# A change to a kernel

A Trainium2 kernel in raw Bass. Each change is traced through the code before it is run; then its result is given, and at the end why.

## The inputs

The reference program's inputs, by name, type and shape:

~~~text
x: float32 [2, 256, 512]
ctx_4096: float32 [2, 512, 512]
L0_attn_norm_w: float32 [512]
L0_attn_in_proj_w: float32 [18560, 512]
L0_attn_conv_w: float32 [10240, 4]
L0_attn_conv_b: float32 [10240]
L0_attn_dt_bias: float32 [128]
L0_attn_A_log: float32 [128]
L0_attn_Dp: float32 [128]
L0_attn_gnorm_w: float32 [8192]
L0_attn_out_proj_w: float32 [512, 8192]
L0_xattn_x1_scale: float32 [1]
L0_xattn_x1_zp: float32 [1]
L0_xattn_x2_scale: float32 [1]
L0_xattn_x2_zp: float32 [1]
L0_ffn_up: float32 [16, 32, 128]
L0_ffn_down: float32 [16, 128, 32]
L0_ffn_perm: int32 [512]
~~~

## The kernel

This version passes the check below. Parts that the changes do not touch are left out, as marked.

~~~python
from contextlib import ExitStack
import concourse.bass as bass
from concourse import mybir
F32 = mybir.dt.float32
F32R = mybir.dt.float32r
BF16 = mybir.dt.bfloat16
I32 = mybir.dt.int32
ALU = mybir.AluOpType
ACT = mybir.ActivationFunctionType
P = 128
BATCH, SEQ, D = 2, 256, 512
TOK = BATCH * SEQ
TT = TOK // P
DK = D // P
GROUPS, HEADS, HD = 8, 128, 64
# ... lines 16 to 18 left out
CT = GC // P
STEPS = GROUPS * CT
TAPS = 4
PAR = TAPS + 1
NIN = 2 + 2 * CT
NCONV = 2 + CT
LEAD = 1
LEAD_CONV = 2
EARLY = 6
EPS = 1e-5
W_RING, RAW_RING = 6, 6
WO_RING, RAWO_RING = 4, 2
E_RING = 4
MASKED = -1e30
CTX = 512
# ... lines 34 to 40 stand in the diff
FIRST_LOADED, FIRST_CAST = 14, 13
def wait(eng, sem, value):
# ... lines 43 to 47 left out
def is_last(n):
    return isinstance(n, int) and n == GROUPS - 1
# ... lines 50 to 55 left out
def step_tiles(n, t):
# ... lines 57 to 61 left out
    back = (n, ("g", t - 1)) if t else (n - 1, ("g", CT - 1))
# ... lines 63 to 94 left out
def lagged(n, t, lag):
    return (n, t - lag) if t >= lag else (n - 1, t - lag + CT)
# ... lines 97 to 102 stand in the diff
        def psum(name, shape):
            return ctx.enter_context(nc.psum_tensor(name, shape, F32))
        def sem(name):
            return ctx.enter_context(nc.semaphore(name))
        res = sb("res", [P, TT, D])
        h_hi = sb("h_hi", [P, DK, TOK], F32R)
        h_lo = sb("h_lo", [P, DK, TOK], F32R)
        raw = sb("raw", [P, RAW_RING, DK * P])
        w_hi = sb("w_hi", [P, W_RING, DK * P], F32R)
        w_lo = sb("w_lo", [P, W_RING, DK * P], F32R)
        rawo = sb("rawo", [P, RAWO_RING, D])
        wo_hi = sb("wo_hi", [P, WO_RING, D], F32R)
        wo_lo = sb("wo_lo", [P, WO_RING, D], F32R)
# ... lines 116 to 124 left out
        z_hi = sb("z_hi", [P, 4, TOK], F32R)
        z_lo = sb("z_lo", [P, 4, TOK], F32R)
        sq = sb("sq", [P, TOK])
        sqsum = sb("sqsum", [P, TOK])
        ident_b = sb("ident_b", [P, P], BF16)
        ident = sb("ident", [P, P])
        ones = sb("ones", [P, 1])
# ... lines 132 to 145 left out
        half = sb("half", [P, 2, TT])
        stats = sb("stats", [P, TT, 6])
        mv = sb("mv", [P, TT, 2])
        rstd = sb("rstd", [P, TT])
# ... lines 150 to 153 left out
        qs = sb("qs", [P, 4])
        qd = sb("qd", [P, 8])
# ... lines 156 to 170 stand in the diff
        ps_y = psum("ps_y", [P, 512])
        ps_t = psum("ps_t", [P, 512])
# ... lines 173 to 176 left out
        s_raw = [sem(f"raw_loaded{i}") for i in range(RAW_RING)]
# ... lines 178 to 183 left out
        s_olo = sem("wo_lo_done")
# ... lines 185 to 187 left out
        s_taps = sem("taps_done")
# ... lines 189 to 191 left out
        s_gate = sem("gate_done")
        s_t = sem("turn_ready")
        s_tf = sem("turn_free")
# ... lines 195 to 201 left out
        s_z1 = sem("y_free")
        s_z = sem("z_done")
        s_zhi = sem("z_hi_done")
        s_zlo = sem("z_lo_done")
        s_sq = sem("square_done")
        s_sqs = sem("square_sum_done")
        s_ss = sem("token_sum_ready")
        s_ms = sem("mean_square_done")
        s_r = sem("rms_done")
        s_ou = sem("wo_used")
        s_oin = sem("out_half_ready")
        s_of = sem("out_added")
# ... lines 214 to 216 left out
        s_v = sem("vector_step")
# ... lines 218 to 234 left out
        s_perm = sem("perm_loaded")
        s_pk = sem("perm_kept")
# ... lines 237 to 240 left out
        s_q2 = sem("context_quantised")
        s_ffw = sem("ffn_loaded")
        s_tp = sem("take_put_ready")
        s_uph = sem("up_hi_done")
        s_upl = sem("up_lo_done")
        s_cq = sem("q2_sums_ready")
        s_cr = sem("q2_sums_kept")
        s_ev = sem("variance_ready")
# ... lines 249 to 276 stand in the diff
        sp_e, sp_w, sp_v, sp_a = (gate[:, i, :] for i in range(4))
        sp_c, sp_l = e_flat[:, 4, :], e_flat[:, 5, :]
        dt_h, acs = z[:, 0, :], z[:, 1, :]
        one_row, sp_r, r1 = sq[:, :], sqsum[:, :], e_flat[:, 6, :]
        perm_row_i = perm_row[:, :].bitcast(I32)
        wdt_raw = rawo[:, 0, :]
        dt_slot = WO_RING - 1
        e1 = e_flat[:, 0:TT, :]
        q1 = e_flat[:, 4:6, :].rearrange("p a n -> p (a n)").bitcast(BF16).rearrange("p (t d) -> p t d", t=TT)
# ... lines 286 to 298 stand in the diff
            return ps_o[:, t, :]
        def feature_bank(k):
            return (ps_in[:, 0, :], ps_in[:, 1, :], ps_y[:, :], ps_t[:, :])[k]
# ... lines 302 to 324 left out
        def _(sp):
# ... lines 326 to 379 left out
            sp.wait_ge(s_acs, 16 * 3)
            load_rows(0, 0)
            sp.wait_ge(s_rows[0], 16)
            load_rows(0, 1)
            load_first(12, 13)
            sp.wait_ge(s_rows[1], 16)
# ... lines 386 to 395 left out
            sp.dma_start(perm_row_i, perm.partition_broadcast(P)).then_inc(s_perm, 16)
            sp.dma_start(perm_col_i[:, :], perm_by_part).then_inc(s_perm, 16)
# ... lines 398 to 400 left out
                step(GROUPS - 1, t)
            load_out(GROUPS - 1, CT - 1)
# ... lines 403 to 418 stand in the diff
            pool.affine_select(out=sel[:, :], in_=sel[:, :], compare_op=ALU.is_ge, fill=0.0, base=0,
                               pattern=[[1, P]], channel_multiplier=-HD).then_inc(s_pp, 1)
# ... lines 421 to 427 left out
            for k, two in enumerate((slice(0, 2), slice(2, 4))):
                pool.wait_ge(s_var, 2 * k + 2)
                pool.tensor_tensor(rstds[:, :, two], rstds[:, :, two], half[:, :, two], ALU.pow).then_inc(s_rst, 1)
            pool.wait_ge(s_pa, 1)
            pool.wait_ge(s_nt, TT)
            pool.tensor_tensor(wo_lo[:, dt_slot, :], wdt_raw, wo_hi[:, dt_slot, :].bitcast(F32),
                               ALU.subtract).then_inc(s_dtw, 1)
            def split(j, slot):
                pool.wait_ge(s_hi, j + 1)
                wait(pool, s_in, j - W_RING + 1)
                pool.tensor_tensor(w_lo[:, slot, :], raw[:, slot, :], w_hi[:, slot, :].bitcast(F32),
                                   ALU.subtract).then_inc(s_lo, 1)
# ... lines 440 to 510 left out
            last_m = GROUPS - 1
# ... lines 512 to 514 left out
            split_out(last_m, CT - 2)
            add_square(last_m, CT - 2)
            split_out(last_m, CT - 1)
# ... lines 518 to 526 stand in the diff
                act.wait_ge(s_raw[slot], loaded)
                wait(act, s_in, j - W_RING + 1)
                act.activation(w_hi[:, slot, :], raw[:, slot, :], ACT.Copy).then_inc(s_hi, 1)
            def cast_in(n, tile):
                cast(tile_index(n, tile), w_slot(n, tile), raw_count(n, tile))
            def cast_out(m, q):
                act.wait_ge(s_rawo[q % RAWO_RING], (CT // RAWO_RING * 16) * m + 16 * (q // RAWO_RING + 1))
                wait(act, s_ou, CT * m + q - WO_RING + 1)
                act.activation(wo_hi[:, q % WO_RING, :], rawo[:, q % RAWO_RING, :], ACT.Copy).then_inc(s_ohi, 1)
            def tap0(n, tile):
# ... lines 537 to 539 left out
                if tile[0] == "h":
                    wait(act, s_z1, CT * n + tile[1] - 3)
                else:
                    act.wait_ge(s_sc, 2 * n + 2)
                at = param_slot(tile) * PAR
                act.activation(conv_dst(tile), in_bank(n, tile), ACT.Identity, scale=curc[:, at + 3:at + 4],
                               bias=curc[:, at + 4:at + 5]).then_inc(s_tap0, 1)
            def tanh_of(c, order, dst):
                act.wait_ge(s_taps, c + 1)
# ... lines 549 to 552 left out
            def tap0_first(tile):
                act.wait_ge(s_in, tile_index(0, tile) + 1)
                par, at = conv_par_of(tile)
                act.activation(conv_dst(tile), in_bank(0, tile), ACT.Identity, scale=par[:, at + 3:at + 4],
                               bias=par[:, at + 4:at + 5]).then_inc(s_tap0, 1)
            def gate_tanh(m, q):
                act.wait_ge(s_in, tile_index(m, ("g", q)) + 1)
                wait(act, s_gate, CT * m + q)
                act.activation(gth[:, :], in_bank(m, ("g", q)), ACT.Tanh, scale=0.5).then_inc(s_gth, 1)
            def exps(m, q):
# ... lines 563 to 566 left out
                for late in (0, 1):
                    for hh in range(2):
                        for b in range(BATCH):
                            h = 2 * q + hh
                            a = e[:, q % E_RING, hh, 2, b, :] if late else e[:, q % E_RING, hh, 0:2, b, :]
                            last = act.activation(a, a, ACT.Exp, bias=nag[:, 2 * b + late, h:h + 1])
                    last.then_inc(s_exp, 1)
            def start_residual(k):
# ... lines 575 to 591 stand in the diff
                act.activation(craw[:, c % C_RING, :], craw[:, c % C_RING, :], ACT.Relu, scale=qd[:, 1:2], bias=qs[:, 3:4])\
                   .then_inc(s_cs, 1)
            def context_keep(c):
                act.wait_ge(s_cc, c + 1)
                act.activation(q2[:, c, :], craw[:, c % C_RING, :], ACT.Identity, bias=offset[:, :]).then_inc(s_q2, 1)
            def dt_softplus():
                act.wait_ge(s_dt, 1)
                act.activation(sp_a, ps_y[:, :], ACT.Abs, bias=hcol[:, 0:1]).then_inc(s_dta, 1)
                act.wait_ge(s_dta, 1)
                act.activation(sp_e, sp_a, ACT.Exp, scale=-1.0).then_inc(s_dta, 1)
                act.wait_ge(s_dta, 2)
                act.activation(sp_l, sp_e, ACT.Ln, bias=1.0).then_inc(s_dta, 1)
                act.wait_ge(s_dta, 3)
                act.activation(sp_r, sp_l, ACT.Exp, scale=-1.0).then_inc(s_dta, 1)
# ... lines 606 to 612 left out
            def scores_kept():
                act.wait_ge(s_sc, 1)
                src = ps_t[:, :].rearrange("p (b k i) -> p b k i", b=BATCH, k=2)
# ... lines 616 to 619 left out
                act.activation(gm[:, 2, :, :].rearrange("p b i -> p (b i)"), ps_y[:, 0:BATCH * P], ACT.Copy,
                               scale=0.25).then_inc(s_gm, 1)
# ... lines 622 to 695 left out
            last_m = GROUPS - 1
            gate_tanh(last_m, CT - 2)
            exps(last_m, CT - 1)
            context_keep(CT - 1)
            cast_out(last_m, CT - 2)
# ... lines 701 to 707 stand in the diff
            act.preload_act_table(ACT.Gelu)
            def norm_scale(t):
# ... lines 710 to 734 stand in the diff
        @block.vector
        def _(dve):
            chain = [0]
            def step_of(ins):
                chain[0] += 1
                ins.then_inc(s_v, 1)
                dve.wait_ge(s_v, chain[0])
# ... lines 742 to 744 left out
            for k, pair in enumerate(((0, 1), (2, 3))):
                two = slice(pair[0], pair[1] + 1)
                for t in pair:
                    dve.wait_ge(s_x[t], 16)
                    dve.bn_stats(stats[:, t, :], res[:, t, :]).then_inc(s_v, 1)
                for t in pair:
                    dve.wait_ge(s_v, 4 * k + 2)
                    dve.bn_aggr(mv[:, t, :], stats[:, t, :]).then_inc(s_v, 1)
                dve.wait_ge(s_v, 4 * k + 4)
                dve.tensor_scalar(rstds[:, 0, two], mv[:, two, 1], EPS, None, ALU.add).then_inc(s_var, 1)
# ... lines 755 to 792 left out
            def skip_params():
                dve.wait_ge(s_skip, 1)
                step_of(dve.tensor_scalar(skipgn[:, :, 0:CT], ps_t[:, 0:GROUPS * CT]
                                          .rearrange("p (g t) -> p g t", g=GROUPS), 0.5, None, ALU.mult))
# ... lines 797 to 803 stand in the diff
                for k in range(2):
                    dve.reciprocal(qd[:, k:k + 1], qs[:, 2 * k:2 * k + 1])
                    dve.tensor_scalar(qd[:, 2 + k:3 + k], qs[:, 2 * k + 1:2 * k + 2], -128.0, None, ALU.add)
                step_of(dve.tensor_tensor(qd[:, 4:5], qs[:, 0:1], qs[:, 2:3], ALU.mult))
# ... lines 808 to 814 stand in the diff
            def context_round(c):
                dve.wait_ge(s_cs, c + 1)
                dve.tensor_scalar(craw[:, c % C_RING, :], craw[:, c % C_RING, :], 255.0, MAGIC, ALU.min, ALU.add)\
                   .then_inc(s_cc, 1)
# ... lines 819 to 829 stand in the diff
                y = dst.rearrange("p (b s) -> p b s", b=BATCH)
                src = bank.rearrange("p (b s) -> p b s", b=BATCH)
# ... lines 832 to 837 left out
                last.then_inc(s_taps, 1)
            def silu_of(c, order, dst):
                dve.wait_ge(s_cth, c + 1)
                dve.scalar_tensor_tensor(dst, th[:, order % 2, :], 1.0, dst, ALU.add, ALU.mult).then_inc(s_conv, 1)
# ... lines 842 to 845 left out
            def gated(m, q):
                dve.wait_ge(s_gth, CT * m + q + 1)
                dve.scalar_tensor_tensor(gate[:, q % 4, :], gth[:, :], 1.0, in_bank(m, ("g", q)), ALU.add, ALU.mult)\
                   .then_inc(s_gate, 1)
# ... lines 850 to 914 left out
            def add_output(t):
                dve.scalar_tensor_tensor(res[:, t, :], out_bank(t), rgrp[:, t:t + 1], res[:, t, :],
                                         ALU.mult, ALU.add).then_inc(s_of, 1)
# ... lines 918 to 993 left out
            last_m = GROUPS - 1
# ... lines 995 to 997 left out
            decays_diagonal(last_m, CT - 1)
            skip_and_gate(last_m, CT - 2)
            gated(last_m, CT - 1)
# ... lines 1001 to 1092 stand in the diff
                (lh, ll), (rh, rl) = lhs, rhs
                pe.matmul(dst, lh, rh, start=first, stop=False)
                pe.matmul(dst, lh, rl, start=False, stop=False)
                return pe.matmul(dst, ll, rh, start=False, stop=last)
# ... lines 1097 to 1105 left out
            for k in range(DK):
                pe.wait_ge(s_nlo, k + 1)
                cols = slice(k * P, (k + 1) * P)
# ... lines 1109 to 1113 left out
            pe.matmul(ps_t[:, 0:GROUPS * CT], sel[:, :], d2[:, :], start=True, stop=True).then_inc(s_skip, 1)
            def project_tile(j, slot, bank):
                pe.wait_ge(s_lo, j + 1)
                for k in range(DK):
                    cols = slice(k * P, (k + 1) * P)
# ... lines 1119 to 1157 left out
            def scores(n):
# ... lines 1159 to 1169 left out
                for b in range(BATCH):
                    at = b * SEQ + P
# ... lines 1172 to 1174 left out
            def outputs(m, q):
                u = CT * m + q
                pe.wait_ge(s_tf, u + 1)
                pe.wait_ge(s_ma, u + 1)
                pe.wait_ge(s_mb, u + 1)
                wait(pe, s_z1, u)
                if q == 0:
                    pe.wait_ge(s_gm, 2 * m + 2)
                for b in range(BATCH):
                    at = b * SEQ
# ... lines 1185 to 1195 left out
            def token_sums(m):
                pe.wait_ge(s_tf, CT * (m + 1) + 2)
                pe.wait_ge(s_sqs, (CT - 1) * (m + 1))
                for t in range(TT):
# ... lines 1200 to 1214 stand in the diff
                pe.wait_ge(s_olo, u + 1)
                if is_first(m) and q == 0:
                    pe.wait_ge(s_taps, conv_index(0, ("h", 2)) + 1)
                    pe.wait_ge(s_gate, 1)
                for t in range(TT):
                    cols = slice(t * P, (t + 1) * P)
                    if q == 0:
# ... lines 1222 to 1230 stand in the diff
                turn(*lagged(n, t, 1))
                outputs(*lagged(n, t, 2))
                for tile in tiles[1:]:
# ... lines 1234 to 1262 left out
            last_m = GROUPS - 1
            turn(last_m, CT - 1)
            outputs(last_m, CT - 2)
# ... lines 1266 to 1333 stand in the diff
                wait(pe, s_gl, i - 1)
                for w, p in ((up_hi, p_hi), (up_hi, p_lo), (up_lo, p_hi)):
                    for j in heads:
                        r = slice(FD * j, FD * (j + 1))
                        last = pe.matmul(ps_o[:, j, :], w[r, k, :], p[r, k, :], start=(w is up_hi and p is p_hi),
                                         stop=(w is up_lo), skip_group_check=True)
                last.then_inc(s_up, 1)
            def down_product(k):
                pe.wait_ge(s_gl, 2 * k + 2)
                for h in range(4 * k, 4 * k + 4):
# ... lines 1344 to 1368 stand in the diff
    w = np.asarray(i["L0_attn_in_proj_w"])
    bcn = GROUPS * P
    def tiles(rows):
# ... lines 1372 to 1410 left out
def kernel(**inputs):
# ... lines 1412 to 1415 left out
    laid = lay_out(np, inputs)
    arrays, args = {}, []
    for name in _INS:
# ... lines 1419 to 1425 stand in the diff
~~~

## The check

Each version is built for the chip and then run in the instruction-level simulator with its race detector on. The run must end, and the outputs must be finite and agree with the reference within bounds. A version can fail by a data race, a semaphore race, a deadlock, NaN or inf, wrong values, a read of memory that it has not written, or a refusal by the build. The simulator fills memory that was never written with NaN and refuses most reads of bytes that still belong to an earlier tile.

## Change 1, to the kernel above

~~~diff
--- before.py
+++ after.py
@@ -34,7 +34,7 @@
 C_RING = 4
 FH, FD, FM = 16, 32, 128
 WARM = 16
-WARM_A, WARM_B = 18, 20
+WARM_B = 14
 MAGIC = 1.5 * 2.0 ** 23
 B_STEP, C_STEP = 4, 6
 FIRST_STEPS = 4
@@ -97,6 +97,7 @@
 def decoder_layer(nc, x, ctx_in, w_in, w_dt, w_out, conv_first, conv_par, norm_w, dt_bias, a_log, d_skip,
                   gnorm, quant, up, down, perm, perm_by_part, out):
     acs_dram = nc.dram_tensor("acs_rows", [HEADS, 3, BATCH, P], F32, kind="Internal").ap()
+    x2_dram = nc.dram_tensor("x2_rows", [D, TOK], F32, kind="Internal").ap()
     with ExitStack() as ctx:
         def sb(name, shape, dt=F32):
             return ctx.enter_context(nc.sbuf_tensor(name, shape, dt))
@@ -156,15 +157,16 @@
         qa = sb("qa", [P, TT])
         qb = sb("qb", [P, TT])
         rowq = sb("rowq", [P, TT])
+        rowsum = sb("rowsum", [P, TT])
+        shift = sb("shift", [P, TT])
         ones_b = sb("ones_b", [P, P], BF16)
         perm_row = sb("perm_row", [P, D])
         iota_row = sb("iota_row", [P, D])
         perm_col_i = sb("perm_col_i", [P, DK], I32)
-        perm_col = sb("perm_col", [P, DK])
         dcol = sb("dcol", [P, DK])
         craw = sb("craw", [P, C_RING, D])
         offset = sb("offset", [P, 1])
-        negrow = sb("negrow", [1, P])
+        zero_point = sb("zero_point", [P, P])
         q2 = sb("q2", [P, BATCH * DK, D], BF16)
         ps_in = psum("ps_in", [P, 2, 512])
         ps_o = psum("ps_o", [P, TT, 512])
@@ -249,28 +251,31 @@
         s_ep = sem("rstd_ready")
         s_aff = sem("quant_scales")
         s_x1 = sem("norm_scaled")
+        s_rn = sem("norm_rounded")
         s_q1 = sem("norm_quantised")
         s_q1t = sem("q1_turned")
         s_q1a = sem("q1T_kept_scalar")
         s_q1v = sem("q1T_kept_vector")
         s_late = sem("residual_finished")
-        s_rs = sem("q1_sums_ready")
         s_rq = sem("row_terms_ready")
         s_pr = sem("product_ready")
-        s_px = sem("row_terms_added")
-        s_f = sem("features")
+        s_px = sem("product_added")
+        s_lnm = sem("layernorm_terms")
+        s_f = sem("features_scalar")
+        s_fv = sem("features_vector")
+        s_xt = sem("residual_turned")
+        s_xk = sem("residual_turned_kept")
+        s_xs = sem("residual_rows_stored")
+        s_xg = sem("residual_rows_gathered")
         s_ft = sem("features_turned")
         s_fhi = sem("features_hi")
         s_flo = sem("features_lo")
         s_p = sem("features_permuted")
-        s_phi = sem("permuted_hi")
         s_plo = sem("permuted_lo")
         s_up = sem("up_ready")
         s_gl = sem("gelu_done")
         s_dn = sem("down_ready")
-        s_dlo = sem("down_split")
-        s_fin = sem("ffn_ready")
-        s_store = sem("out_tile_ready")
+        s_store = sem("out_rows_ready")
         s_out = sem("out_stored")
         e_flat = e[:, :, :, :, :, :].rearrange("p s h k b i -> p (s h k b i)").rearrange("p (a n) -> p a n", n=TOK)
         v = gate
@@ -286,13 +291,14 @@
         q1T = e_flat[:, 6:8, :].rearrange("p a n -> p (a n)").bitcast(BF16)\
             .rearrange("p (b k n) -> p b k n", b=BATCH, k=DK)
         take = w_hi[:, 0:DK, :]
-        put = w_lo[:, 0:DK, :]
         up_raw = raw[:, 0, :].rearrange("p (k m) -> p k m", k=DK)
         down_sb = raw[:, 1, :].rearrange("p (h d) -> p h d", h=FH)
         up_hi, up_lo = (w[:, DK, :].rearrange("p (k m) -> p k m", k=DK) for w in (w_hi, w_lo))
         colrow = craw[0:1, 0:BATCH, :]
         f_hi, f_lo = h_hi, h_lo
         p_hi, p_lo = z_hi, z_lo
+        x2_turned = [raw[:, RAW_RING - DK + k, :] for k in range(DK)]
+        x2_rows = [rawo[:, 0, :], rawo[:, 1, :], z[:, 0, :], z[:, 1, :]]
         gel = [gate[:, i:i + 2, :] for i in (0, 2)] + [hid[:, i:i + 2, :] for i in (0, 2)] + \
             [e_flat[:, i:i + 2, :] for i in (4, 6, 8)] + [bc[:, :, :]]
         def out_bank(t):
@@ -403,16 +409,17 @@
             sp.wait_ge(s_lo, NIN * GROUPS)
             sp.dma_start(raw[:, 0, :], up).then_inc(s_ffw, 16)
             sp.dma_start(raw[:, 1, :], down).then_inc(s_ffw, 16)
-            for t in range(TT):
-                sp.wait_ge(s_store, t + 1)
-                sp.dma_start(out[t * P:(t + 1) * P, :], res[:, t, :]).then_inc(s_out, 16)
-            sp.wait_ge(s_out, 16 * TT)
+            for k in range(DK):
+                sp.wait_ge(s_xk, k + 1)
+                sp.dma_start(x2_dram[k * P:(k + 1) * P, :], x2_turned[k]).then_inc(s_xs, 16)
+            sp.wait_ge(s_out, 16 * DK)
         @block.gpsimd
         def _(pool):
             pool.memset(offset[:, :], -(MAGIC + 128.0))
             pool.memset(half[:, :, :], -0.5).then_inc(s_pp, 1)
             pool.memset(ident[:, :], 0.0).then_inc(s_pp, 1)
             pool.memset(sel[:, :], 1.0).then_inc(s_pp, 1)
+            pool.memset(zero_point[:, :], 0.0)
             pool.wait_ge(s_pp, 3)
             pool.affine_select(out=ident[:, :], in_=ident[:, :], compare_op=ALU.not_equal, fill=1.0, base=0,
                                pattern=[[-1, P]], channel_multiplier=1).then_inc(s_pp, 1)
@@ -518,9 +525,24 @@
             group_rms(last_m)
             pool.wait_ge(s_uph, 1)
             pool.tensor_tensor(up_lo, up_raw, up_hi.bitcast(F32), ALU.subtract).then_inc(s_upl, 1)
-            for k, tiles in enumerate((slice(0, 2), slice(2, 4), slice(0, 2), slice(2, 4))):
+            def rstd_of(k, two):
                 pool.wait_ge(s_ev, k + 1)
-                pool.tensor_tensor(rstd[:, tiles], rstd[:, tiles], half[:, 0, tiles], ALU.pow).then_inc(s_ep, 1)
+                pool.tensor_tensor(rstd[:, two], rstd[:, two], half[:, 0, two], ALU.pow).then_inc(s_ep, 1)
+            front, back = slice(0, 2), slice(2, 4)
+            rstd_of(0, front)
+            rstd_of(1, back)
+            rstd_of(2, front)
+            rstd_of(3, back)
+            pool.wait_ge(s_perm, 32)
+            pool.wait_ge(s_xs, 16 * DK)
+            for k in range(DK):
+                pool.indirect_dma_start(x2_rows[k], None, x2_dram[:, :],
+                                        bass.IndirectOffsetOnAxis(ap=perm_col_i[:, k:k + 1], axis=0))\
+                    .then_inc(s_xg, 16)
+            for k in range(DK):
+                pool.wait_ge(s_store, k + 1)
+                pool.indirect_dma_start(out[:, :], bass.IndirectOffsetOnAxis(ap=perm_col_i[:, k:k + 1], axis=0),
+                                        x2_rows[k], None).then_inc(s_out, 16)
         @block.scalar
         def _(act):
             def cast(j, slot, loaded):
@@ -575,17 +597,22 @@
                 act.wait_ge(s_v, 2 * TT + 2)
                 act.activation(res[:, k, :], res[:, k, :], ACT.Identity, scale=resc[:, 0, k:k + 1],
                                bias=resc[:, 1, k:k + 1]).then_inc(s_res, 1)
-            def z_high_and_square(m, q):
+            def z_high(m, q):
                 u = CT * m + q
                 act.wait_ge(s_z, u + 1)
                 wait(act, s_ou, u - 3)
                 act.activation(z_hi[:, q % 4, :], z[:, q % 2, :], ACT.Copy,
                                scale=curs[:, CT + q:CT + q + 1]).then_inc(s_zhi, 1)
+            def square(m, q):
+                act.wait_ge(s_z, CT * m + q + 1)
                 if q == 0:
                     wait(act, s_ss, m)
                 else:
                     wait(act, s_sqs, (CT - 1) * m + q - 1)
                 act.activation(sqsum[:, :] if q == 0 else sq[:, :], z[:, q % 2, :], ACT.Square).then_inc(s_sq, 1)
+            def z_high_and_square(m, q):
+                z_high(m, q)
+                square(m, q)
             def context_scale(c):
                 act.wait_ge(s_ctx[c % C_RING], 16 * (c // C_RING + 1))
                 act.wait_ge(s_qd, 1)
@@ -701,7 +728,8 @@
             z_high_and_square(last_m, CT - 2)
             gate_tanh(last_m, CT - 1)
             cast_out(last_m, CT - 1)
-            z_high_and_square(last_m, CT - 1)
+            square(last_m, CT - 1)
+            z_high(last_m, CT - 1)
             act.wait_ge(s_ffw, 32)
             act.wait_ge(s_in, NIN * GROUPS)
             act.activation(up_hi, up_raw, ACT.Copy).then_inc(s_uph, 1)
@@ -710,25 +738,58 @@
                 act.wait_ge(s_aff, t // 2 + 1)
                 act.activation(e1[:, t, :], res[:, t, :], ACT.Relu, scale=qa[:, t:t + 1],
                                bias=qb[:, t:t + 1]).then_inc(s_x1, 1)
-            act.wait_ge(s_cq, 1)
-            act.activation(colrow, ps_in[0:1, :, :], ACT.Copy).then_inc(s_cr, 1)
-            for t in range(TT):
-                norm_scale(t)
+            def norm_keep(t):
+                act.wait_ge(s_rn, t + 1)
+                act.activation(q1[:, t, :], e1[:, t, :], ACT.Identity, bias=offset[:, :],
+                               accum_out=rowsum[:, t:t + 1]).then_inc(s_q1, 1)
+            def column_sums(b):
+                act.wait_ge(s_cq, b + 1)
+                act.activation(colrow[:, b, :], ps_in[0:1, b, :], ACT.Copy).then_inc(s_cr, 1)
+            def normalise(t):
+                act.wait_ge(s_lnm, t // 2 + 1)
+                act.activation(e1[:, t, :], res[:, t, :], ACT.Identity, scale=rstd[:, t:t + 1],
+                               bias=shift[:, t:t + 1]).then_inc(s_f, 1)
+            column_sums(0)
+            column_sums(1)
+            norm_scale(0)
+            norm_scale(1)
+            norm_keep(0)
+            norm_keep(1)
             act.wait_ge(s_q1t, 1)
-            act.activation(q1T[:, 0, :, :], ps_y[:, :].bitcast(BF16).rearrange("p (k n) -> p k n", k=DK), ACT.Copy)\
-               .then_inc(s_q1a, 1)
+            act.activation(q1T[:, 0, 0:2, :], ps_y[:, :].bitcast(BF16).rearrange("p (k n) -> p k n", k=DK)[:, 0:2, :],
+                           ACT.Copy).then_inc(s_q1a, 1)
+            norm_scale(2)
+            norm_scale(3)
+            norm_keep(2)
+            norm_keep(3)
             act.wait_ge(s_q1t, 2)
             act.activation(q1T[:, 1, 0:2, :], ps_t[:, :].bitcast(BF16).rearrange("p (k n) -> p k n", k=DK)[:, 0:2, :],
                            ACT.Copy).then_inc(s_q1a, 1)
+            act.activation(q1T[:, 1, 2:4, :],
+                           ps_in[:, 1, :].bitcast(BF16).rearrange("p (k n) -> p k n", k=DK)[:, 2:4, :],
+                           ACT.Copy).then_inc(s_q1a, 1)
+            def finish_residual(t):
+                act.wait_ge(s_rq, 1)
+                if t < TT - 1:
+                    act.wait_ge(s_f, t + 1)
+                else:
+                    act.wait_ge(s_fv, 1)
+                act.activation(res[:, t, :], res[:, t, :], ACT.Identity, bias=rowq[:, t:t + 1]).then_inc(s_late, 1)
+            normalise(0)
+            normalise(1)
+            finish_residual(0)
+            finish_residual(1)
+            normalise(2)
+            finish_residual(2)
             act.wait_ge(s_ft, 1)
+            act.activation(f_hi[:, 0, :], feature_bank(0), ACT.Copy).then_inc(s_fhi, 1)
+            act.activation(f_hi[:, 1, :], feature_bank(1), ACT.Copy).then_inc(s_fhi, 1)
+            finish_residual(3)
+            act.activation(f_hi[:, 2, :], feature_bank(2), ACT.Copy).then_inc(s_fhi, 1)
+            act.activation(f_hi[:, 3, :], feature_bank(3), ACT.Copy).then_inc(s_fhi, 1)
+            act.wait_ge(s_xt, 1)
             for k in range(DK):
-                act.activation(f_hi[:, k, :], feature_bank(k), ACT.Copy).then_inc(s_fhi, 1)
-            act.wait_ge(s_rq, 1)
-            for t in range(TT):
-                act.activation(res[:, t, :], res[:, t, :], ACT.Identity, bias=rowq[:, t:t + 1]).then_inc(s_late, 1)
-            for k in range(DK):
-                act.wait_ge(s_p, k + 1)
-                act.activation(p_hi[:, k, :], feature_bank(k), ACT.Copy).then_inc(s_phi, 1)
+                act.activation(x2_turned[k], out_bank(k), ACT.Copy).then_inc(s_xk, 1)
             for i in range(FH // 2):
                 act.wait_ge(s_up, i + 1)
                 act.activation(gel[i], up_banks(i), ACT.Gelu).then_inc(s_gl, 1)
@@ -797,7 +858,6 @@
             def perm_numbers():
                 dve.wait_ge(s_perm, 32)
                 dve.tensor_copy(perm_row[:, :], perm_row_i).then_inc(s_pk, 1)
-                dve.tensor_copy(perm_col[:, :], perm_col_i[:, :]).then_inc(s_pk, 1)
             def quant_steps():
                 dve.wait_ge(s_pp, 4)
                 dve.tensor_copy(ident_b[:, :], ident[:, :])
@@ -808,7 +868,7 @@
                 step_of(dve.tensor_scalar(qd[:, 5:6], qd[:, 2:3], -1.0, None, ALU.mult))
             def quant_terms():
                 dve.wait_ge(s_iota, 1)
-                dve.tensor_scalar(negrow[:, :], iota_row[0:1, 0:P], 0.0, qd[0:1, 5:6], ALU.mult, ALU.add)
+                dve.tensor_scalar(zero_point[0:1, :], iota_row[0:1, 0:P], 0.0, qd[0:1, 5:6], ALU.mult, ALU.add)
                 dve.tensor_scalar(qd[:, 6:7], qd[:, 2:3], float(D), None, ALU.mult)
                 dve.scalar_tensor_tensor(qd[:, 7:8], qd[:, 3:4], -1.0, qd[:, 4:5], ALU.mult, ALU.mult)\
                    .then_inc(s_qd, 1)
@@ -819,11 +879,9 @@
             def one_hot(k):
                 if k == 0:
                     dve.wait_ge(s_iota, 2)
-                    dve.wait_ge(s_pk, 2)
+                    dve.wait_ge(s_pk, 1)
                     dve.wait_ge(s_in, LEAD + NIN * GROUPS - 1)
                 dve.tensor_scalar(take[:, k, :], perm_row[:, :], dcol[:, k:k + 1], None, ALU.is_equal)\
-                   .then_inc(s_tp, 1)
-                dve.tensor_scalar(put[:, k, :], iota_row[:, :], perm_col[:, k:k + 1], None, ALU.is_equal)\
                    .then_inc(s_tp, 1)
             def taps_of(c, dst, bank, par, at):
                 dve.wait_ge(s_tap0, c + 1)
@@ -1001,92 +1059,89 @@
             z_low(last_m, CT - 2)
             skip_and_gate(last_m, CT - 1)
             z_low(last_m, CT - 1)
-            for k in range(DK):
-                one_hot(k)
             mean_square(last_m)
-            def variance(tiles):
+            dve.wait_ge(s_r, GROUPS)
+            def statistics(t):
+                dve.bn_stats(stats[:, t, :], res[:, t, :]).then_inc(s_v, 1)
+                chain[0] += 1
+            def add_attention(t):
+                dve.wait_ge(s_oin, t + 1)
+                add_output(t)
+                dve.wait_ge(s_of, TT * last_m + t + 1)
+                statistics(t)
+            def moments(two):
                 dve.wait_ge(s_v, chain[0])
-                for t in tiles:
+                for t in range(two.start, two.stop):
                     dve.bn_aggr(mv[:, t, :], stats[:, t, :]).then_inc(s_v, 1)
                 chain[0] += 2
                 dve.wait_ge(s_v, chain[0])
-                two = slice(tiles[0], tiles[0] + 2)
                 dve.tensor_scalar(rstd[:, two], mv[:, two, 1], EPS, None, ALU.add).then_inc(s_ev, 1)
-            def statistics(t):
-                dve.bn_stats(stats[:, t, :], res[:, t, :]).then_inc(s_v, 1)
-                chain[0] += 1
-            def quant_scales(tiles):
-                two = slice(tiles[0], tiles[0] + 2)
+            def quant_scales(two):
+                dve.wait_ge(s_ep, 1 + two.start // 2)
                 step_of(dve.tensor_scalar(qa[:, two], rstd[:, two], qd[:, 0:1], None, ALU.mult))
                 step_of(dve.tensor_tensor(qb[:, two], mv[:, two, 0], qa[:, two], ALU.mult))
                 dve.tensor_scalar(qb[:, two], qb[:, two], -1.0, qs[:, 1:2], ALU.mult, ALU.add).then_inc(s_aff, 1)
+            def norm_terms(two):
+                dve.wait_ge(s_ep, 3 + two.start // 2)
+                dve.scalar_tensor_tensor(shift[:, two], mv[:, two, 0], -1.0, rstd[:, two], ALU.mult, ALU.mult)\
+                   .then_inc(s_lnm, 1)
             def round_norm(t):
                 dve.wait_ge(s_x1, t + 1)
-                step_of(dve.tensor_scalar(e1[:, t, :], e1[:, t, :], 255.0, MAGIC, ALU.min, ALU.add))
-                dve.tensor_scalar(q1[:, t, :], e1[:, t, :], -(MAGIC + 128.0), None, ALU.add).then_inc(s_q1, 1)
-            def normalise(t):
-                dve.wait_ge(s_ep, 3 + t // 2)
-                dve.tensor_scalar(e1[:, t, :], res[:, t, :], mv[:, t, 0:1], rstd[:, t:t + 1],
-                                  ALU.subtract, ALU.mult).then_inc(s_f, 1)
-            dve.wait_ge(s_r, GROUPS)
-            for pair in ((0, 1), (2, 3)):
-                for t in pair:
-                    if t < TT - 1:
-                        dve.wait_ge(s_oin, t + 1)
-                    else:
-                        dve.wait_ge(s_ou, STEPS)
-                    add_output(t)
-                dve.wait_ge(s_of, TT * last_m + pair[1] + 1)
-                for t in pair:
-                    statistics(t)
-                if 2 in pair:
-                    dve.wait_ge(s_ep, 1)
-                    quant_scales((0, 1))
-                variance(pair)
+                dve.tensor_scalar(e1[:, t, :], e1[:, t, :], 255.0, MAGIC, ALU.min, ALU.add).then_inc(s_rn, 1)
+            def add_product(t):
+                dve.wait_ge(s_pr, t + 1)
+                dve.scalar_tensor_tensor(res[:, t, :], out_bank(t), qd[:, 4:5], res[:, t, :],
+                                         ALU.mult, ALU.add).then_inc(s_px, 1)
+                dve.wait_ge(s_px, t + 1)
+                statistics(t)
+            front, back = slice(0, 2), slice(2, 4)
+            add_attention(0)
+            add_attention(1)
+            moments(front)
+            add_attention(2)
+            quant_scales(front)
+            dve.wait_ge(s_oin, 4)
+            add_output(3)
             round_norm(0)
+            dve.wait_ge(s_of, TT * GROUPS)
+            statistics(3)
             round_norm(1)
-            dve.wait_ge(s_ep, 2)
-            quant_scales((2, 3))
+            moments(back)
+            one_hot(0)
+            quant_scales(back)
+            dve.wait_ge(s_q1t, 1)
+            dve.tensor_copy(q1T[:, 0, 2:4, :], ps_in[:, 0, :].bitcast(BF16).rearrange("p (k n) -> p k n", k=DK)[:, 2:4, :])\
+               .then_inc(s_q1v, 1)
             round_norm(2)
             round_norm(3)
-            dve.wait_ge(s_q1t, 2)
-            dve.tensor_copy(q1T[:, 1, 2:4, :], ps_in[:, 1, :].bitcast(BF16).rearrange("p (k n) -> p k n", k=DK)[:, 2:4, :])\
-               .then_inc(s_q1v, 1)
-            def add_product(t):
-                dve.wait_ge(s_pr, t + 1)
-                step_of(dve.scalar_tensor_tensor(res[:, t, :], out_bank(t), qd[:, 4:5], res[:, t, :],
-                                                 ALU.mult, ALU.add))
-                statistics(t)
+            one_hot(1)
             add_product(0)
             add_product(1)
-            variance((0, 1))
+            moments(front)
             add_product(2)
-            normalise(0)
-            normalise(1)
+            norm_terms(front)
+            dve.wait_ge(s_q1, TT)
+            dve.tensor_scalar(rowq[:, :], rowsum[:, :], qd[:, 6:7], qd[:, 7:8], ALU.subtract, ALU.mult)               .then_inc(s_rq, 1)
             add_product(3)
-            variance((2, 3))
-            dve.wait_ge(s_rs, 1)
-            dve.tensor_scalar(rowq[:, :], ps_y[:, 0:TT], qd[:, 6:7], qd[:, 7:8], ALU.subtract, ALU.mult)\
-               .then_inc(s_rq, 1)
-            normalise(2)
-            normalise(3)
+            moments(back)
+            one_hot(2)
+            one_hot(3)
+            norm_terms(back)
+            dve.tensor_scalar(e1[:, 3, :], res[:, 3, :], mv[:, 3, 0:1], rstd[:, 3:4],
+                              ALU.subtract, ALU.mult).then_inc(s_fv, 1)
             for k in range(DK):
                 dve.wait_ge(s_fhi, k + 1)
                 dve.tensor_tensor(f_lo[:, k, :], feature_bank(k), f_hi[:, k, :].bitcast(F32), ALU.subtract)\
                    .then_inc(s_flo, 1)
             for k in range(DK):
-                dve.wait_ge(s_phi, k + 1)
+                dve.wait_ge(s_p, k + 1)
+                step_of(dve.tensor_copy(p_hi[:, k, :], feature_bank(k)))
                 dve.tensor_tensor(p_lo[:, k, :], feature_bank(k), p_hi[:, k, :].bitcast(F32), ALU.subtract)\
                    .then_inc(s_plo, 1)
+            dve.wait_ge(s_xg, 16 * DK)
             for k in range(DK):
                 dve.wait_ge(s_dn, k + 1)
-                src = feature_bank(k)
-                step_of(dve.tensor_copy(f_hi[:, k, :], src))
-                dve.tensor_tensor(f_lo[:, k, :], src, f_hi[:, k, :].bitcast(F32), ALU.subtract).then_inc(s_dlo, 1)
-            for t in range(TT):
-                dve.wait_ge(s_fin, t + 1)
-                dve.wait_ge(s_late, t + 1)
-                dve.tensor_tensor(res[:, t, :], res[:, t, :], out_bank(t), ALU.add).then_inc(s_store, 1)
+                dve.tensor_tensor(x2_rows[k], x2_rows[k], feature_bank(k), ALU.add).then_inc(s_store, 1)
         @block.tensor
         def _(pe):
             def split3(dst, lhs, rhs, first, last):
@@ -1200,15 +1255,11 @@
                     last = pe.matmul(ps_t[:, t:t + 1], sqsum[:, t * P:(t + 1) * P], ones[:, :],
                                      start=True, stop=True)
                 last.then_inc(s_ss, 1)
-            def last_token_sums():
-                pe.wait_ge(s_tf, STEPS)
-                pe.wait_ge(s_sqs, (CT - 1) * GROUPS - 1)
-                pe.wait_ge(s_sq, STEPS)
+            def last_token_sums(part):
                 for t in range(TT):
-                    for part in (sqsum, sq):
-                        last = pe.matmul(ps_t[:, t:t + 1], part[:, t * P:(t + 1) * P], ones[:, :],
-                                         start=(part is sqsum), stop=(part is sq))
-                last.then_inc(s_ss, 1)
+                    last = pe.matmul(ps_t[:, t:t + 1], part[:, t * P:(t + 1) * P], ones[:, :],
+                                     start=(part is sqsum and t == 0), stop=(part is sq), skip_group_check=True)
+                return last
             def out_tile(m, q):
                 u = CT * m + q
                 pe.wait_ge(s_zlo, u + 1)
@@ -1222,9 +1273,11 @@
                         wait(pe, s_of, TT * m - TT + t + 1)
                     last = split3(out_bank(t), (z_hi[:, q % 4, cols], z_lo[:, q % 4, cols]),
                                   (wo_hi[:, q % WO_RING, :], wo_lo[:, q % WO_RING, :]), q == 0, q == CT - 1)
-                    if is_last(m) and q == CT - 1 and t < TT - 1:
-                        last.then_inc(s_oin, 1)
                 last.then_inc(s_ou, 1)
+            def last_out_part(q, t):
+                cols = slice(t * P, (t + 1) * P)
+                return split3(out_bank(t), (z_hi[:, q % 4, cols], z_lo[:, q % 4, cols]),
+                              (wo_hi[:, q % WO_RING, :], wo_lo[:, q % WO_RING, :]), False, q == CT - 1)
             def step(n, t):
                 tiles = step_tiles(n, t)
                 project(*tiles[0])
@@ -1266,68 +1319,105 @@
             project(last_m, ("g", CT - 1))
             outputs(last_m, CT - 1)
             out_tile(last_m, CT - 3)
-            out_tile(last_m, CT - 2)
-            last_token_sums()
-            out_tile(last_m, CT - 1)
+            pe.wait_ge(s_tf, STEPS)
+            pe.wait_ge(s_sqs, (CT - 1) * GROUPS - 1)
+            last_token_sums(sqsum)
+            pe.wait_ge(s_zlo, STEPS - 1)
+            pe.wait_ge(s_olo, STEPS - 1)
+            last_out_part(CT - 2, 0)
+            last_out_part(CT - 2, 1)
+            pe.wait_ge(s_sq, STEPS)
+            last_token_sums(sq).then_inc(s_ss, 1)
+            pe.wait_ge(s_zlo, STEPS)
+            pe.wait_ge(s_olo, STEPS)
+            last_out_part(CT - 1, 0).then_inc(s_oin, 1)
+            last_out_part(CT - 1, 1).then_inc(s_oin, 1)
+            for t in (2, 3):
+                last = last_out_part(CT - 2, t)
+                if t == 3:
+                    last.then_inc(s_ou, 1)
+                last_out_part(CT - 1, t).then_inc(s_oin, 1)
             def keep_busy(bank, count):
                 for _ in range(count):
                     pe.matmul(bank, ones_b[:, :], q2[:, 0, :], start=True, stop=True, skip_group_check=True)
+            def turn_q1(t):
+                pe.wait_ge(s_q1, t + 1)
+                for k in range(DK):
+                    bank = (ps_in[:, t // 2, :] if k >= 2 else ps_y[:, :] if t < 2 else ps_t[:, :]).bitcast(BF16)
+                    at = k * 2 * P + (t % 2) * P
+                    last = pe.transpose(bank[:, at:at + P], q1[:, t, k * P:(k + 1) * P], ident_b[:, :])
+                if t % 2:
+                    last.then_inc(s_q1t, 1)
+            def rank_one(t):
+                pe.wait_ge(s_cr, t // 2 + 1)
+                pe.wait_ge(s_of, TT * (GROUPS - 1) + t + 1)
+                pe.matmul(out_bank(t), zero_point[:, :], craw[:, t // 2, :], start=True, stop=False,
+                          skip_group_check=True)
+            def product(t):
+                pe.wait_ge(s_q1a, 1 if t < 2 else 3)
+                pe.wait_ge(s_q1v, 1)
+                for k in range(DK):
+                    last = pe.matmul(out_bank(t), q1T[:, t // 2, k, (t % 2) * P:(t % 2 + 1) * P],
+                                     q2[:, (t // 2) * DK + k, :], start=False, stop=(k == DK - 1),
+                                     skip_group_check=True)
+                last.then_inc(s_pr, 1)
+            def turn_features(t):
+                if t < TT - 1:
+                    pe.wait_ge(s_f, t + 1)
+                else:
+                    pe.wait_ge(s_fv, 1)
+                for k in range(DK):
+                    last = pe.transpose(feature_bank(k)[:, t * P:(t + 1) * P], e1[:, t, k * P:(k + 1) * P],
+                                        ident[:, :])
+                return last
+            def turn_residual(t):
+                pe.wait_ge(s_late, t + 1)
+                for k in range(DK):
+                    last = pe.transpose(out_bank(k)[:, t * P:(t + 1) * P], res[:, t, k * P:(k + 1) * P], ident[:, :])
+                return last
             pe.wait_ge(s_q2, BATCH * DK)
             pe.wait_ge(s_taps, LEAD_CONV + NCONV * GROUPS - 2)
             pe.wait_ge(s_gate, STEPS)
             for b in range(BATCH):
                 for k in range(DK):
-                    last = pe.matmul(ps_in[0:1, b, :], ones_b[:, 0:1], q2[:, b * DK + k, :],
+                    last = pe.matmul(ps_in[:, b, :], ones_b[:, :], q2[:, b * DK + k, :],
                                      start=(k == 0), stop=(k == DK - 1))
-            last.then_inc(s_cq, 1)
+                last.then_inc(s_cq, 1)
             pe.wait_ge(s_z1, STEPS)
-            keep_busy(ps_y[:, :], WARM_A)
-            pe.wait_ge(s_cr, 1)
-            pe.wait_ge(s_of, TT * GROUPS)
-            for t in range(TT):
-                pe.matmul(out_bank(t), negrow[:, :], colrow[:, t // 2, :], start=True, stop=False,
-                          skip_group_check=True)
             pe.wait_ge(s_ms, GROUPS)
-            for t in range(TT):
-                pe.wait_ge(s_q1, t + 1)
-                for k in range(DK):
-                    bank = (ps_y[:, :] if t < 2 else ps_t[:, :] if k < 2 else ps_in[:, 1, :]).bitcast(BF16)
-                    at = k * 2 * P + (t % 2) * P
-                    last = pe.transpose(bank[:, at:at + P], q1[:, t, k * P:(k + 1) * P], ident_b[:, :])
-                if t % 2:
-                    last.then_inc(s_q1t, 1)
-            for t in range(TT):
-                pe.wait_ge(s_q1a, t // 2 + 1)
-                if t // 2:
-                    pe.wait_ge(s_q1v, 1)
-                for k in range(DK):
-                    last = pe.matmul(out_bank(t), q1T[:, t // 2, k, (t % 2) * P:(t % 2 + 1) * P],
-                                     q2[:, (t // 2) * DK + k, :], start=False, stop=(k == DK - 1),
+            rank_one(0)
+            rank_one(1)
+            turn_q1(0)
+            turn_q1(1)
+            rank_one(2)
+            rank_one(3)
+            product(0)
+            product(1)
+            turn_q1(2)
+            turn_q1(3)
+            product(2)
+            product(3)
+            keep_busy(ps_in[:, 0, :], WARM_B)
+            turn_features(0)
+            turn_features(1)
+            pe.wait_ge(s_px, TT)
+            turn_residual(0)
+            turn_residual(1)
+            turn_features(2)
+            turn_features(3).then_inc(s_ft, 1)
+            turn_residual(2)
+            pe.wait_ge(s_tp, DK)
+            def take_part(k, part):
+                for d in range(DK):
+                    pe.wait_ge(s_flo, max(k, d if part is f_lo else 0) + 1)
+                    pe.wait_ge(s_fhi, d + 1)
+                    last = pe.matmul(feature_bank(k), take[:, d, k * P:(k + 1) * P], part[:, d, :],
+                                     start=(d == 0 and part is f_hi), stop=(d == DK - 1 and part is f_lo),
                                      skip_group_check=True)
-                last.then_inc(s_pr, 1)
-            for t in range(TT):
-                for k in range(DK):
-                    last = pe.matmul(ps_y[:, t:t + 1], q1T[:, t // 2, k, (t % 2) * P:(t % 2 + 1) * P],
-                                     ones_b[:, 0:1], start=(k == 0), stop=(k == DK - 1))
-            last.then_inc(s_rs, 1)
-            keep_busy(ps_in[:, 0, :], WARM_B)
-            for t in range(TT):
-                pe.wait_ge(s_f, t + 1)
-                if t == 0:
-                    pe.wait_ge(s_rq, 1)
-                for k in range(DK):
-                    last = pe.transpose(feature_bank(k)[:, t * P:(t + 1) * P], e1[:, t, k * P:(k + 1) * P],
-                                        ident[:, :])
-            last.then_inc(s_ft, 1)
-            pe.wait_ge(s_tp, 2 * DK)
-            for k in range(DK):
-                for d in range(DK):
-                    pe.wait_ge(s_flo, max(k, d) + 1)
-                    for part in (f_hi, f_lo):
-                        last = pe.matmul(feature_bank(k), take[:, d, k * P:(k + 1) * P], part[:, d, :],
-                                         start=(d == 0 and part is f_hi), stop=(d == DK - 1 and part is f_lo),
-                                         skip_group_check=True)
-                last.then_inc(s_p, 1)
+                return last
+            def take_features(k):
+                take_part(k, f_hi)
+                take_part(k, f_lo).then_inc(s_p, 1)
             def up_pair(i):
                 k, heads = i // 2, (2 * (i % 2), 2 * (i % 2) + 1)
                 pe.wait_ge(s_plo, k + 1)
@@ -1344,25 +1434,26 @@
                     last = pe.matmul(feature_bank(k)[FD * (h % 4):FD * (h % 4) + FD, :], down_sb[:, h, :],
                                      gel[h // 2][:, h % 2, :], start=True, stop=True, skip_group_check=True)
                 last.then_inc(s_dn, 1)
-            def put_back(k, t):
-                pe.wait_ge(s_dlo, k + 1)
-                for part in (f_hi, f_lo):
-                    last = pe.matmul(out_bank(t), part[:, k, t * P:(t + 1) * P], put[:, k, :],
-                                     start=(k == 0 and part is f_hi), stop=(k == DK - 1 and part is f_lo),
-                                     skip_group_check=True)
-                if k == DK - 1:
-                    last.then_inc(s_fin, 1)
+            take_part(0, f_hi)
+            turn_residual(3).then_inc(s_xt, 1)
+            take_part(0, f_lo).then_inc(s_p, 1)
+            take_features(1)
+            pe.wait_ge(s_xk, DK)
             pe.wait_ge(s_upl, 1)
             up_pair(0)
             up_pair(1)
-            for k in range(1, DK):
-                up_pair(2 * k)
-                up_pair(2 * k + 1)
-                down_product(k - 1)
-            down_product(DK - 1)
-            for k in range(DK):
-                for t in range(TT):
-                    put_back(k, t)
+            take_features(2)
+            up_pair(2)
+            up_pair(3)
+            take_features(3)
+            up_pair(4)
+            up_pair(5)
+            down_product(0)
+            down_product(1)
+            up_pair(6)
+            up_pair(7)
+            down_product(2)
+            down_product(3)
 _INS = ["x", "ctx", "w_in", "w_dt", "w_out", "conv_first", "conv_par", "norm_w", "dt_bias", "a_log", "d_skip",
         "gnorm", "quant", "up", "down", "perm", "perm_by_part"]
 def lay_out(np, i):
@@ -1419,7 +1510,7 @@
         a = np.ascontiguousarray(laid[name])
         arrays[f"in_{name}"] = a
         args.append(nc.dram_tensor(f"in_{name}", a.shape, mybir.dt.from_np(a.dtype), kind="ExternalInput").ap())
-    args.append(nc.dram_tensor("out_x", (TOK, D), F32, kind="ExternalOutput").ap())
+    args.append(nc.dram_tensor("out_x", (D, TOK), F32, kind="ExternalOutput").ap())
     decoder_layer(nc, *args)
     r = run_bass_kernel_spmd(nc, [arrays], core_ids=[0])
-    return r.results[0]["out_x"].reshape(BATCH, SEQ, D)
+    return np.ascontiguousarray(r.results[0]["out_x"].T).reshape(BATCH, SEQ, D)
~~~

### Trace

1. Hunks in order.
- Constants: WARM_A goes, WARM_B is 14.
- DRAM: `x2_dram` [512,512] is new.
- SBUF: `rowsum`, `shift` and `zero_point` come in; `perm_col` and `negrow` go.
- Semaphores: s_rn, s_lnm, s_fv, s_xt, s_xk, s_xs, s_xg are new; s_rs, s_phi, s_dlo, s_fin go.
- Aliases: `put` goes; `x2_turned` is raw slots 2..5; `x2_rows` is rawo 0,1 and z 0,1.
- SP stores the turned residual; Pool gathers and scatters rows.
- ACT: last square before z_high, norm_keep with `accum_out`, normalise, finish_residual.
- DVE: the tail is reordered and one_hot builds `take` only.
- PE: split token sums, last_out_part, rank_one over 128 rows, turn_residual, new up/down order.
- Host: output is [D,TOK], transposed.

2. Space. Added: 16+16+512 B. Removed: 16+512 B. The tensor sizes grow by 16 B per partition. PSUM remains 2+4+1+1 = 8 banks.

3. Is `zero_point` fully written before `rank_one`? Pool memsets [P,P] with no increment; DVE writes row 0 after `s_iota` 1. The iota itself is not printed, but the memset is near the head of Pool's block. Each Q7 core takes its own share in order, so a later completed Pool instruction covers the memset. PE reads after `s_of` 29, far behind DVE's write. Rows 1..127 of `craw[:, 0:2, :]` hold finite rounded context values, times 0. Row 0 is colrow, awaited by `s_cr`. The product is the old rank-one term, with no NaN source.

4. Token sums, CT=8, STEPS=64. `s_sqs` 55 means tiles 0..6 are summed. The sqsum part starts only at t=0, which clears the bank's bits. Columns 1..3 then overwrite, being clear, and the sq part with start False adds. Does anything write ps_t between the parts? Only `last_out_part(CT-2, 0/1)`, into ps_o. ACT's last square waits `s_sqs` 49+6=55, so Pool has finished reading sq; PE waits `s_sq` 64. The sums are right.

5. Last output tiles. Columns t=0,1 take q=6, then q=7; t=2,3 take both in turn. Tile 6 waits s_zlo/s_olo 63, tile 7 waits 64. Every ps_o bank gets each product once, start False. `s_oin` goes 1,2,3,4. `s_ou` now ends at 63. The old DVE wait for 64 became `s_oin` 4; the printed ACT waits need at most 60. No printed wait needs 64.

6. DVE head. add_attention(0), (1), (2) wait s_of 29, 30, 31; tile 3 waits 32 before its statistics. moments(front), moments(back), then the same again give s_ev 1..4, matching Pool's four `rstd_of`. quant_scales waits s_ep 1 and 2; norm_terms waits 3 and 4. Does `chain` drift? statistics adds 1 per increment, moments adds 2 for two bn_aggr, step_of adds 1. It stays equal to s_v.

7. q1 path. PE's rank_one(0) needs s_cr 1, so ACT has read ps_in bank 0 before turn_q1(0) writes it. turn_q1(0..1) write ps_y and ps_in 0; turn_q1(2..3) write ps_t and ps_in 1 after s_cr 2. ps_y and ps_t are freed by s_z1 and s_ms. k=2, t=1 lands at bf16 column 640, inside 1024. q1T of batch 0 is copied by ACT (s_q1a 1) and DVE (s_q1v 1), batch 1 by ACT alone (s_q1a 3); product waits match.

8. Cycle? DVE waits s_q1t 1 after quant_scales(back); that needs PE's turns and ACT's norm_keep(0..1), which need s_rn 1 and 2, already given. ACT then gets s_aff 2. DVE's later rounds give s_rn 3 and 4 before add_product(0). rank_one(2..3) need s_of 31 and 32, both earlier on DVE. No cycle.

9. rowsum. norm_keep adds -(MAGIC+128) to integers MAGIC..MAGIC+255, giving exact -128..127; sums over 512 are exact in fp32, and ScalarE has an accumulator output. DVE reads after `s_q1` 4. Whether the builder writes this output without first reading it the Trainium skill does not detail; an accumulator output is ordinary.

10. Is res changed while still read? add_product(t) follows s_pr, which follows ACT's norm_scale of that pair. finish_residual(0..2) wait s_rq and s_f; statistics precede moments and s_lnm. Tile 3 waits `s_fv` 1, so DVE's read is over. The row constant does not affect the layer norm, as before.

11. Feature turns. keep_busy uses ps_in 0 after s_q1v; turn_features uses all four feature banks, free after s_q1a 3. turn_residual writes all ps_o banks after `s_px` 4. ACT meets finish_residual(2) before s_ft, so PE's turn_residual(0..1) and turn_features(2) cannot block it; tile 3 is finished between f_hi 1 and 2, before PE's turn_residual(3).

12. take_part(k, f_hi) waits s_flo k+1 before bank k is overwritten, and s_fhi d+1 per operand; the f_lo part waits each d+1. Hi starts, lo adds, and the intervening turn_residual(3) touches ps_o. `s_tp` counts 4, matching DK. up_pair(0) comes after s_xk 4, so ACT has emptied ps_o. up_pair(i) waits s_gl i-1. down_product(k) overwrites bank k after s_plo k+1, awaited by the up_pair before it.

13. DRAM path. SP stores slot k after s_xk k+1. raw 2..5 are free because s_ffw follows SP's wait on all s_lo. Pool waits s_perm 32 and s_xs 64, the full total, before gathering. Is rawo or z still being read? s_olo 64, s_zlo 64 and ACT's own order precede s_xk, hence the gather. DVE waits s_xg 64 before adding. Row k*128+p gets x2 row perm[k*128+p], and the feature bank holds the same permuted feature. The scatter sends it to row perm of `out`, and the host transposes. SP waits s_out 64. Unique indices follow from a permutation.

14. p_hi is now copied by DVE through step_of before p_lo reads it; F32R writes by tensor_copy existed already. Removing the second `s_pk` increment matches the wait changed to 1.

15. Weighing. No printed line gives a fault. The riskiest new access is the gather into rawo/z with its DRAM read, closed by `pool.wait_ge(s_xs, 16 * DK)`. Next come the split token sums, closed by the single start at t==0. The forecast is that the version passes.

Verdict before the run: it passes the check (chance of passing: 83 in 100).

### Result

The version passed the check.

## Why change 1 passed

A near version failed with a data race:

~~~text
PsumBankConflict: PSUM bank conflict (core 0): DVE READ(ps_y) and the earlier Activation READ(ps_y) both use PSUM bank 6, partitions 0-31, and nothing orders them: the earlier instruction is Activation instruction #1115 and engine DVE is only synchronized with Activation instructions through #1114.
Prior Instruction I-2356 : ACT Activation wait:S[q1_turned]>=1 out=[dt.bfloat16@e_set+6144:[[12288, 128], [1, 512]]] in=[dt.bfloat16@ps_y_set:[[1024, 128], [1, 512]], 0, 1, 0] func=ActivationFunctionType.Copy  update:S[q1T_kept_scalar]++1
[cut]
~~~

From that version to this one:

~~~diff
--- before.py
+++ after.py
@@ -1111,5 +1111,5 @@
             quant_scales(back)
             dve.wait_ge(s_q1t, 1)
-            dve.tensor_copy(q1T[:, 0, 2:4, :], ps_y[:, :].bitcast(BF16).rearrange("p (k n) -> p k n", k=DK)[:, 2:4, :])\
+            dve.tensor_copy(q1T[:, 0, 2:4, :], ps_in[:, 0, :].bitcast(BF16).rearrange("p (k n) -> p k n", k=DK)[:, 2:4, :])\
                .then_inc(s_q1v, 1)
             round_norm(2)
@@ -1344,5 +1344,5 @@
                 pe.wait_ge(s_q1, t + 1)
                 for k in range(DK):
-                    bank = (ps_y[:, :] if t < 2 else ps_t[:, :] if k < 2 else ps_in[:, 1, :]).bitcast(BF16)
+                    bank = (ps_in[:, t // 2, :] if k >= 2 else ps_y[:, :] if t < 2 else ps_t[:, :]).bitcast(BF16)
                     at = k * 2 * P + (t % 2) * P
                     last = pe.transpose(bank[:, at:at + P], q1[:, t, k * P:(k + 1) * P], ident_b[:, :])
~~~

The likeliest break is the q1 copy, newly split between two engines. ACT copies `q1T[:, 0, 0:2, :]` from `ps_y`. DVE copies `q1T[:, 0, 2:4, :]`. Both wait only for `s_q1t` 1, and no wait orders one copy against the other.

In the passing version `turn_q1` picks `ps_in[:, t // 2, :] if k >= 2`, so for t = 0, 1 the k = 2, 3 turns land in `ps_in` bank 0 and DVE reads there. ACT reads k = 0, 1 from `ps_y`. Two engines, two banks. The earlier contents of `ps_in` bank 0 are gone: `column_sums(0)` reads them, and PE's `rank_one(0)` waits `s_cr` 1 before the turns.

The near version left k = 2, 3 of t < 2 in `ps_y`, at other columns. Its message names DVE READ and Activation READ of `ps_y`, bank 6, the Activation being I-2356, which waits `q1_turned` >= 1 and increments `q1T_kept_scalar`. Disjoint columns and two reads do not help. The PSUM page gives the rule: any two engines on one bank and 32-partition quadrant at once collide, ScalarE read with VectorE read included. On trn2 that would raise an error and mostly return wrong data if the copies overlap; not run here. For batch 1 ACT makes both copies, so the two-engine rule does not apply between them.

The trace in hindsight. The forecast was right. Step 7 decided it, but only partly: it placed the turns in `ps_y`, `ps_in` 0, `ps_t` and `ps_in` 1 and matched the product waits. It never set ACT's and DVE's two batch 0 copies side by side, though both hang on `s_q1t` 1 alone, and the near version fails exactly there. Step 15 named the gather and the split token sums as riskiest instead. 

The result settles, for the simulator, the `accum_out` doubt of step 9. Step 3 rested on an iota that is not printed, and step 4 on CT=8, whose `GC` is left out; the pass supports both without showing the lines.

To carry over. When a PSUM evacuation is split between ScalarE and VectorE behind one semaphore, check that the two halves lie in different banks (or quadrants); disjoint columns of one bank are a conflict even for two reads.
